# First full version of the embedding-gather, pairwise-dot and three-layer MLP kernel, hand-synchronised on five engines with a software-pipelined loop over tile pairs

A Trainium2 kernel in raw Bass, reviewed for correctness before it was run.

## The reference

~~~python
import numpy as np
import jax
import jax.numpy as jnp
def _softmax(x, axis=-1):
    return jax.nn.softmax(x, axis=axis)
def _gelu(x):
    return jax.nn.gelu(x, approximate=True)
def _silu(x):
    return jax.nn.silu(x)
def _sigmoid(x):
    return jax.nn.sigmoid(x)
def _layernorm(x, axis=-1, eps=1e-05):
    m = jnp.mean(x, axis=axis, keepdims=True)
    v = jnp.var(x, axis=axis, keepdims=True)
    return (x - m) / jnp.sqrt(v + eps)
def _scatter_add(tgt, idx, src, axis=0):
    return tgt.at[idx].add(src)
def _segment_sum(src, seg, n):
    return jax.ops.segment_sum(src, seg, n)
kernel_name = 'mk_dlrm_tower_d1_rec_r8_bbb537'
def setup_inputs(seed: int=0):
    np.random.seed(seed)
    _w = jnp.asarray
    def _rec_inputs():
        import jax
        import jax.numpy as jnp
        _tk = jax.random.key(seed)
        dense_ctx = jax.random.normal(jax.random.fold_in(_tk, 190), (2048, 16), jnp.float32)
        ids = jnp.stack([jax.random.randint(jax.random.fold_in(_tk, 200 + f), (2048,), 0, v, jnp.int32) for f, v in enumerate([1000, 12500, 125000, 1250, 1000, 1250, 1000, 1250, 1250, 12500, 12500, 12500, 1000, 12500, 1250, 12500, 12500, 1000, 1000, 1250, 12500, 1250, 1250, 1250, 1000, 1250, 1000])], axis=1)
        tbl_0 = 0.05 * jax.random.normal(jax.random.fold_in(_tk, 500 + 0), (1000, 128), jnp.float32)
        tbl_1 = 0.05 * jax.random.normal(jax.random.fold_in(_tk, 500 + 1), (12500, 128), jnp.float32)
        tbl_2 = 0.05 * jax.random.normal(jax.random.fold_in(_tk, 500 + 2), (125000, 128), jnp.float32)
        tbl_3 = 0.05 * jax.random.normal(jax.random.fold_in(_tk, 500 + 3), (1250, 128), jnp.float32)
        tbl_4 = 0.05 * jax.random.normal(jax.random.fold_in(_tk, 500 + 4), (1000, 128), jnp.float32)
        tbl_5 = 0.05 * jax.random.normal(jax.random.fold_in(_tk, 500 + 5), (1250, 128), jnp.float32)
        tbl_6 = 0.05 * jax.random.normal(jax.random.fold_in(_tk, 500 + 6), (1000, 128), jnp.float32)
        tbl_7 = 0.05 * jax.random.normal(jax.random.fold_in(_tk, 500 + 7), (1250, 128), jnp.float32)
        tbl_8 = 0.05 * jax.random.normal(jax.random.fold_in(_tk, 500 + 8), (1250, 128), jnp.float32)
        tbl_9 = 0.05 * jax.random.normal(jax.random.fold_in(_tk, 500 + 9), (12500, 128), jnp.float32)
        tbl_10 = 0.05 * jax.random.normal(jax.random.fold_in(_tk, 500 + 10), (12500, 128), jnp.float32)
        tbl_11 = 0.05 * jax.random.normal(jax.random.fold_in(_tk, 500 + 11), (12500, 128), jnp.float32)
        tbl_12 = 0.05 * jax.random.normal(jax.random.fold_in(_tk, 500 + 12), (1000, 128), jnp.float32)
        tbl_13 = 0.05 * jax.random.normal(jax.random.fold_in(_tk, 500 + 13), (12500, 128), jnp.float32)
        tbl_14 = 0.05 * jax.random.normal(jax.random.fold_in(_tk, 500 + 14), (1250, 128), jnp.float32)
        tbl_15 = 0.05 * jax.random.normal(jax.random.fold_in(_tk, 500 + 15), (12500, 128), jnp.float32)
        tbl_16 = 0.05 * jax.random.normal(jax.random.fold_in(_tk, 500 + 16), (12500, 128), jnp.float32)
        tbl_17 = 0.05 * jax.random.normal(jax.random.fold_in(_tk, 500 + 17), (1000, 128), jnp.float32)
        tbl_18 = 0.05 * jax.random.normal(jax.random.fold_in(_tk, 500 + 18), (1000, 128), jnp.float32)
        tbl_19 = 0.05 * jax.random.normal(jax.random.fold_in(_tk, 500 + 19), (1250, 128), jnp.float32)
        tbl_20 = 0.05 * jax.random.normal(jax.random.fold_in(_tk, 500 + 20), (12500, 128), jnp.float32)
        tbl_21 = 0.05 * jax.random.normal(jax.random.fold_in(_tk, 500 + 21), (1250, 128), jnp.float32)
        tbl_22 = 0.05 * jax.random.normal(jax.random.fold_in(_tk, 500 + 22), (1250, 128), jnp.float32)
        tbl_23 = 0.05 * jax.random.normal(jax.random.fold_in(_tk, 500 + 23), (1250, 128), jnp.float32)
        tbl_24 = 0.05 * jax.random.normal(jax.random.fold_in(_tk, 500 + 24), (1000, 128), jnp.float32)
        tbl_25 = 0.05 * jax.random.normal(jax.random.fold_in(_tk, 500 + 25), (1250, 128), jnp.float32)
        tbl_26 = 0.05 * jax.random.normal(jax.random.fold_in(_tk, 500 + 26), (1000, 128), jnp.float32)
        _rk = jax.random.fold_in(_tk, 7)
        W_top1 = 0.0521996 * jax.random.normal(jax.random.fold_in(_tk, 801), (367, 512), jnp.float32)
        W_top2 = 0.0441942 * jax.random.normal(jax.random.fold_in(_tk, 802), (512, 256), jnp.float32)
        W_top3 = 0.0625 * jax.random.normal(jax.random.fold_in(_tk, 803), (256, 1), jnp.float32)
        b_top1 = jnp.zeros((512,), jnp.float32)
        b_top2 = jnp.zeros((256,), jnp.float32)
        return (dense_ctx, ids, tbl_0, tbl_1, tbl_2, tbl_3, tbl_4, tbl_5, tbl_6, tbl_7, tbl_8, tbl_9, tbl_10, tbl_11, tbl_12, tbl_13, tbl_14, tbl_15, tbl_16, tbl_17, tbl_18, tbl_19, tbl_20, tbl_21, tbl_22, tbl_23, tbl_24, tbl_25, tbl_26, W_top1, b_top1, W_top2, b_top2, W_top3)
    dense_ctx, ids, tbl_0, tbl_1, tbl_2, tbl_3, tbl_4, tbl_5, tbl_6, tbl_7, tbl_8, tbl_9, tbl_10, tbl_11, tbl_12, tbl_13, tbl_14, tbl_15, tbl_16, tbl_17, tbl_18, tbl_19, tbl_20, tbl_21, tbl_22, tbl_23, tbl_24, tbl_25, tbl_26, W_top1, b_top1, W_top2, b_top2, W_top3 = _rec_inputs()
    def _L0_rec_setup():
        import jax, jax.numpy as jnp
        import numpy as np
        def _tri_indices(num_feas):
            return np.array([i * num_feas + j for j in range(1, num_feas) for i in range(j)], dtype=np.int32)
        key = jax.random.key(seed)
        batch, num_feas, embed_dim = (2048, 27, 128)
        inputs = jax.random.normal(key, (batch, num_feas, embed_dim), dtype=jnp.float32)
        return {'inputs': inputs, 'num_feas': num_feas}
    _L0_rec_all = _L0_rec_setup()
    _L0_rec_in = {k: v for k, v in _L0_rec_all.items() if k in ()}
    del _L0_rec_all
    return {'dense_ctx': dense_ctx, 'ids': ids, 'tbl_0': tbl_0, 'tbl_1': tbl_1, 'tbl_2': tbl_2, 'tbl_3': tbl_3, 'tbl_4': tbl_4, 'tbl_5': tbl_5, 'tbl_6': tbl_6, 'tbl_7': tbl_7, 'tbl_8': tbl_8, 'tbl_9': tbl_9, 'tbl_10': tbl_10, 'tbl_11': tbl_11, 'tbl_12': tbl_12, 'tbl_13': tbl_13, 'tbl_14': tbl_14, 'tbl_15': tbl_15, 'tbl_16': tbl_16, 'tbl_17': tbl_17, 'tbl_18': tbl_18, 'tbl_19': tbl_19, 'tbl_20': tbl_20, 'tbl_21': tbl_21, 'tbl_22': tbl_22, 'tbl_23': tbl_23, 'tbl_24': tbl_24, 'tbl_25': tbl_25, 'tbl_26': tbl_26, 'W_top1': W_top1, 'b_top1': b_top1, 'W_top2': W_top2, 'b_top2': b_top2, 'W_top3': W_top3}
def reference(dense_ctx, ids, tbl_0, tbl_1, tbl_2, tbl_3, tbl_4, tbl_5, tbl_6, tbl_7, tbl_8, tbl_9, tbl_10, tbl_11, tbl_12, tbl_13, tbl_14, tbl_15, tbl_16, tbl_17, tbl_18, tbl_19, tbl_20, tbl_21, tbl_22, tbl_23, tbl_24, tbl_25, tbl_26, W_top1, b_top1, W_top2, b_top2, W_top3):
    import jax
    import jax.numpy as jnp
    def _L0_rec_ref(inputs, num_feas):
        import jax, jax.numpy as jnp
        import numpy as np
        def _tri_indices(num_feas):
            return np.array([i * num_feas + j for j in range(1, num_feas) for i in range(j)], dtype=np.int32)
        dot = jnp.einsum('bnd,bmd->bnm', inputs, inputs)
        idx = jnp.asarray(_tri_indices(num_feas))
        flat = dot.reshape(inputs.shape[0], num_feas * num_feas)
        return flat[:, idx]
    e = jnp.stack([tbl_0[ids[:, 0]], tbl_1[ids[:, 1]], tbl_2[ids[:, 2]], tbl_3[ids[:, 3]], tbl_4[ids[:, 4]], tbl_5[ids[:, 5]], tbl_6[ids[:, 6]], tbl_7[ids[:, 7]], tbl_8[ids[:, 8]], tbl_9[ids[:, 9]], tbl_10[ids[:, 10]], tbl_11[ids[:, 11]], tbl_12[ids[:, 12]], tbl_13[ids[:, 13]], tbl_14[ids[:, 14]], tbl_15[ids[:, 15]], tbl_16[ids[:, 16]], tbl_17[ids[:, 17]], tbl_18[ids[:, 18]], tbl_19[ids[:, 19]], tbl_20[ids[:, 20]], tbl_21[ids[:, 21]], tbl_22[ids[:, 22]], tbl_23[ids[:, 23]], tbl_24[ids[:, 24]], tbl_25[ids[:, 25]], tbl_26[ids[:, 26]]], axis=1)
    z = _L0_rec_ref(e, 27)
    z = z.reshape(z.shape[0], -1)
    h = jnp.concatenate([z, dense_ctx], axis=1)
    h = jnp.maximum(h @ W_top1 + b_top1, 0.0)
    h = jnp.maximum(h @ W_top2 + b_top2, 0.0)
    y = h @ W_top3
    return y
_drawn_inputs = setup_inputs
def setup_inputs(seed=0):
    import zlib
    import numpy as np
    out = dict(_drawn_inputs(seed))
    spreads = {'b_top1': (0.0, 0.1), 'b_top2': (0.0, 0.1)}
    factors = {}
    for name, (base, spread) in spreads.items():
        noise = np.random.default_rng([zlib.crc32(name.encode()), seed]).standard_normal(out[name].shape)
        drawn = base * np.exp(spread * noise) if base else spread * noise
        out[name] = jnp.asarray(drawn.astype(out[name].dtype))
    for name, factor in factors.items():
        out[name] = (out[name] * factor).astype(out[name].dtype)
    return out
~~~

## The kernel

A first version; none has passed the check yet.

The kernel gathers 27 embedding rows per sample and transposes them on TensorE so that the embedding dimension lies on partitions. Each matmul then multiplies four samples against themselves, and only the diagonal blocks are kept. Those dot products go into a `dots` layout whose seven slots match a zero-padded `w1_sb`, so the triangular selection and the concatenation with the dense context become part of layer 1. Tiles run in pairs. Transposes of one tile interleave with products of the other and with the MLP of the previous pair, while VectorE and ScalarE share the PSUM evacuation.

~~~python
import concourse.bass as bass
from concourse import mybir
F32 = mybir.dt.float32
ALU = mybir.AluOpType
ACT = mybir.ActivationFunctionType
P = 128
QUAD = 32
NF = 27
D = 128
BATCH = 2048
TILES = BATCH // P
PAIRS = TILES // 2
CTX = 16
H1, H2 = 512, 256
C1, C2 = H1 // P, H2 // P
TG = 4
NTG = -(-NF // TG)
SG = 4
RG = 8
ROUNDS = P // (SG * RG)
NJ = NF - 1
JS = 7
def features_of(g):
    return list(range(TG * g, min(TG * g + TG, NF)))
def build(nc, dense_ctx, ids, tables, W1, b1, W2, b2, W3, out):
    ids_tiles = ids.rearrange("(p t) f -> p t f", t=TILES)
    ctx_tiles = dense_ctx.rearrange("(p t) c -> p t c", t=TILES)
    from contextlib import ExitStack
    stack = ExitStack()
    with stack:
        def sb(name, shape, dt=F32):
            return stack.enter_context(nc.sbuf_tensor(name, shape, dt))
        def ps(name, shape):
            return stack.enter_context(nc.psum_tensor(name, shape, F32))
        def sem(name):
            return stack.enter_context(nc.semaphore(name))
        ids_sb = [sb(f"ids_{h}", [P, NF], mybir.dt.int32) for h in range(2)]
        ctx_sb = [sb(f"ctx_{h}", [P, CTX]) for h in range(2)]
        rows = [sb(f"rows_{h}", [P, NF, D]) for h in range(2)]
        embT = [sb(f"embT_{h}", [P, P, QUAD]) for h in range(2)]
        dots = sb("dots", [P, JS, 2 * P])
        w1_sb = sb("w1_sb", [P, JS, H1])
        w2_sb = sb("w2_sb", [P, C1, H2])
        w3_sb = sb("w3_sb", [P, C2])
        b1_sb = sb("b1_sb", [P, C1])
        b2_sb = sb("b2_sb", [P, C2])
        h1_sb = sb("h1_sb", [P, C1, 2 * P])
        h2_sb = sb("h2_sb", [P, C2, 2 * P])
        y_sb = sb("y_sb", [P, TILES])
        ident = sb("ident", [P, P])
        pT = [ps(f"pT_{n}", [P, TG, P]) for n in range(2)]
        pG = [ps(f"pG_{n}", [P, RG, P]) for n in range(2)]
        pM = [ps(f"pM_{n}", [P, 2, 2 * P]) for n in range(2)]
        pY = pM[0][:, 1, 0:2]
        consts_loaded = sem("consts_loaded")
        w1_zeroed = sem("w1_zeroed")
        ident_steps = sem("ident_steps")
        zeroed = sem("zeroed")
        ids_loaded = [sem(f"ids_loaded_{h}") for h in range(2)]
        ctx_loaded = [sem(f"ctx_loaded_{h}") for h in range(2)]
        arrived = [[sem(f"arrived_{h}_{g}") for g in range(NTG)] for h in range(2)]
        rows_free = sem("rows_free")
        tiles_begun = sem("tiles_begun")
        transposed = sem("transposed")
        embT_v = sem("embT_v")
        embT_s = sem("embT_s")
        ctx_copied = sem("ctx_copied")
        multiplied = sem("multiplied")
        dots_v = sem("dots_v")
        dots_s = sem("dots_s")
        h1_summed = sem("h1_summed")
        h1_v, h1_s = sem("h1_v"), sem("h1_s")
        h2_summed = sem("h2_summed")
        h2_v, h2_s = sem("h2_v"), sem("h2_s")
        y_summed = sem("y_summed")
        y_copied = sem("y_copied")
        stored = sem("stored")
        N_CONSTS = (NF - 1) + 1 + 4
        block = stack.enter_context(nc.Block())
        @block.sync
        def _(sp):
            def load_tile(h, i):
                sp.dma_start(ids_sb[h][:, :], ids_tiles[:, 2 * i + h, :]).then_inc(ids_loaded[h], 16)
                sp.dma_start(ctx_sb[h][:, :], ctx_tiles[:, 2 * i + h, :]).then_inc(ctx_loaded[h], 16)
            for h in range(2):
                load_tile(h, 0)
            sp.dma_start(w2_sb[:, :, :], W2.rearrange("(c p) n -> p c n", p=P)).then_inc(consts_loaded, 16)
            sp.dma_start(w3_sb[:, :], W3.rearrange("(c p) o -> p (c o)", p=P),
                         allow_slow_non_contiguous=True).then_inc(consts_loaded, 16)
            sp.dma_start(b1_sb[:, :], b1.rearrange("(c p) -> p c", p=P),
                         allow_slow_non_contiguous=True).then_inc(consts_loaded, 16)
            sp.dma_start(b2_sb[:, :], b2.rearrange("(c p) -> p c", p=P),
                         allow_slow_non_contiguous=True).then_inc(consts_loaded, 16)
            with sp.Fori(1, PAIRS) as i:
                for h in range(2):
                    sp.wait_ge(transposed, 2 * NTG * i + NTG * (h - 1))
                    load_tile(h, i)
            sp.wait_ge(y_copied, PAIRS + 1)
            sp.dma_start(out.rearrange("(p t) o -> p (t o)", t=TILES), y_sb[:, :]).then_inc(stored, 16)
            sp.wait_ge(stored, 16)
        @block.gpsimd
        def _(pool):
            def gather_pair(i, first):
                for h in range(2):
                    if not first:
                        pool.wait_ge(transposed, 2 * NTG * i + NTG * (h - 1))
                        pool.sem_inc(rows_free, 1)
                    pool.wait_ge(ids_loaded[h], 16 * i + 16)
                    pool.sem_inc(tiles_begun, 1)
                    for g in range(NTG):
                        for f in features_of(g):
                            pool.indirect_dma_start(
                                rows[h][:, f, :], None, tables[f],
                                bass.IndirectOffsetOnAxis(ids_sb[h][:, f:f + 1], 0),
                            ).then_inc(arrived[h][g], 16)
            pool.memset(ident[:, :], 0.0).then_inc(ident_steps, 1)
            pool.wait_ge(ident_steps, 1)
            pool.affine_select(out=ident[:, :], in_=ident[:, :], compare_op=ALU.not_equal, fill=1.0,
                               base=0, pattern=[[-1, P]], channel_multiplier=1).then_inc(ident_steps, 1)
            gather_pair(0, True)
            with pool.Fori(1, PAIRS) as i:
                gather_pair(i, False)
        @block.tensor
        def _(pe):
            def transpose_group(h, g, i, first=False):
                n = NTG * h + g
                pe.wait_ge(arrived[h][g], 16 * len(features_of(g)) * (i + 1))
                if n >= 2 or not first:
                    pe.wait_ge((embT_v, embT_s)[n % 2], NTG * i + n // 2)
                for k, f in enumerate(features_of(g)):
                    last = nc.tensor.transpose(pT[n % 2][:, k, :], rows[h][:, f, :], ident[:, :])
                if g == NTG - 1:
                    pe.wait_ge(ctx_loaded[h], 16 * i + 16)
                    last = nc.tensor.transpose(pT[n % 2][0:CTX, TG - 1, :], ctx_sb[h][:, :], ident[:, :])
                last.then_inc(transposed, 1)
            def multiply_round(h, k, i, first=False):
                if k == 0:
                    pe.wait_ge(embT_v, NTG * i + (4, 7)[h])
                    pe.wait_ge(embT_s, NTG * i + (3, 7)[h])
                if not (first and k < 2):
                    pe.wait_ge(dots_v, 2 * ROUNDS * i + ROUNDS * h + k - 1)
                    pe.wait_ge(dots_s, 2 * ROUNDS * i + ROUNDS * h + k - 1)
                for n in range(RG):
                    s = SG * (RG * k + n)
                    last = nc.tensor.matmul(
                        pG[k % 2][:, n, 0:SG * NJ],
                        embT[h][:, s:s + SG, :].rearrange("p s f -> p (s f)"),
                        embT[h][:, s:s + SG, 1:NF], start=True, stop=True)
                last.then_inc(multiplied, 1)
            def layer1(i):
                pe.wait_ge(dots_v, 2 * ROUNDS * (i + 1))
                pe.wait_ge(dots_s, 2 * ROUNDS * (i + 1))
                pe.wait_ge(ctx_copied, 2 * i + 2)
                pe.wait_ge(y_copied, i + 1)
                for c in range(C1):
                    for s in range(JS):
                        last = nc.tensor.matmul(pM[c // 2][:, c % 2, :], w1_sb[:, s, P * c:P * c + P], dots[:, s, :],
                                                start=(s == 0), stop=(s == JS - 1))
                    if c % 2:
                        last.then_inc(h1_summed, 1)
            def layer2(i):
                pe.wait_ge(h1_s, 2 * i + 2)
                pe.wait_ge(h1_v, 2 * i + 2)
                for c in range(C2):
                    for k in range(C1):
                        last = nc.tensor.matmul(pM[c][:, 0, :], w2_sb[:, k, P * c:P * c + P], h1_sb[:, k, :],
                                                start=(k == 0), stop=(k == C1 - 1))
                    last.then_inc(h2_summed, 1)
            def layer3(i):
                pe.wait_ge(h2_s, i + 1)
                pe.wait_ge(h2_v, i + 1)
                for h in range(2):
                    for k in range(C2):
                        last = nc.tensor.matmul(pY[:, h:h + 1], h2_sb[:, k, P * h:P * h + P],
                                                w3_sb[:, k:k + 1], start=(k == 0), stop=(k == C2 - 1))
                last.then_inc(y_summed, 1)
            pe.wait_ge(ident_steps, 2)
            for g in range(NTG):
                transpose_group(0, g, 0, first=True)
            pe.wait_ge(zeroed, 3)
            for g in range(NTG):
                transpose_group(1, g, 0, first=True)
                if g < ROUNDS:
                    multiply_round(0, g, 0, first=True)
            pe.wait_ge(consts_loaded, 16 * N_CONSTS)
            with pe.Fori(1, PAIRS) as i:
                for g in range(NTG):
                    if g == 5:
                        layer2(i - 1)
                    if g == 6:
                        layer3(i - 1)
                    transpose_group(0, g, i)
                    if g < ROUNDS:
                        multiply_round(1, g, i - 1)
                    if g == 4:
                        layer1(i - 1)
                for g in range(NTG):
                    transpose_group(1, g, i)
                    if g < ROUNDS:
                        multiply_round(0, g, i)
            for g in range(ROUNDS):
                multiply_round(1, g, PAIRS - 1)
            layer1(PAIRS - 1)
            layer2(PAIRS - 1)
            layer3(PAIRS - 1)
        def copy_dots(copy, h, k, quadrants, done):
            for q in quadrants:
                for r in range(4):
                    j0, j1 = max(JS * r, 1), min(JS * r + JS, NF)
                    s0 = P * h + SG * RG * k + q
                    last = copy(
                        dots[QUAD * r:QUAD * r + QUAD, j0 - JS * r:j1 - JS * r, s0:s0 + SG * RG - SG + 1:SG]
                        .rearrange("p j n -> p n j"),
                        pG[k % 2][QUAD * q:QUAD * q + QUAD, :, NJ * q + j0 - 1:NJ * q + j1 - 1])
            last.then_inc(done, 1)
        def embT_of(h, g):
            f = features_of(g)
            return embT[h][:, :, f[0]:f[-1] + 1].rearrange("p s f -> p f s")
        @block.vector
        def _(dve):
            def copy_group(h, g, i):
                n = NTG * h + g
                if n % 2 == 0:
                    dve.wait_ge(transposed, 2 * NTG * i + n + 1)
                    if g == NTG - 1:
                        nc.vector.tensor_copy(dots[0:CTX, 0, P * h:P * h + P], pT[0][0:CTX, TG - 1, :])\
                            .then_inc(ctx_copied, 1)
                    nc.vector.tensor_copy(embT_of(h, g), pT[0][:, 0:len(features_of(g)), :]).then_inc(embT_v, 1)
            def copy_round(h, k, i):
                dve.wait_ge(multiplied, 2 * ROUNDS * i + ROUNDS * h + k + 1)
                copy_dots(nc.vector.tensor_copy, h, k, (0, 1), dots_v)
            def relu1(i):
                dve.wait_ge(h1_summed, 2 * i + 2)
                for c in (2, 3):
                    nc.vector.tensor_scalar(h1_sb[:, c, :], pM[1][:, c % 2, :], b1_sb[:, c:c + 1], 0.0, ALU.add, ALU.max)\
                        .then_inc(h1_v, 1)
            def relu2(i):
                dve.wait_ge(h2_summed, C2 * i + 2)
                nc.vector.tensor_scalar(h2_sb[:, 1, :], pM[1][:, 0, :], b2_sb[:, 1:2], 0.0, ALU.add, ALU.max)\
                    .then_inc(h2_v, 1)
            def copy_y(i):
                dve.wait_ge(y_summed, i + 1)
                nc.vector.tensor_copy(y_sb[:, bass.ds(2 * i, 2)], pY).then_inc(y_copied, 1)
            nc.vector.memset(w1_sb[:, :, :], 0.0).then_inc(w1_zeroed, 1)
            nc.vector.memset(embT[0][:, :, NF:QUAD], 0.0).then_inc(zeroed, 1)
            nc.vector.memset(embT[1][:, :, NF:QUAD], 0.0).then_inc(zeroed, 1)
            nc.vector.memset(dots[:, :, :], 0.0).then_inc(zeroed, 1)
            nc.vector.memset(y_sb[:, :], 0.0).then_inc(y_copied, 1)
            dve.wait_ge(zeroed, 3)
            for g in range(NTG):
                copy_group(0, g, 0)
            for g in range(NTG):
                copy_group(1, g, 0)
                if g < ROUNDS:
                    copy_round(0, g, 0)
            dve.wait_ge(consts_loaded, 16 * N_CONSTS)
            with dve.Fori(1, PAIRS) as i:
                for g in range(NTG):
                    if g == 5:
                        relu2(i - 1)
                    if g == 6:
                        copy_y(i - 1)
                    copy_group(0, g, i)
                    if g < ROUNDS:
                        copy_round(1, g, i - 1)
                    if g == 4:
                        relu1(i - 1)
                for g in range(NTG):
                    copy_group(1, g, i)
                    if g < ROUNDS:
                        copy_round(0, g, i)
            for g in range(ROUNDS):
                copy_round(1, g, PAIRS - 1)
            relu1(PAIRS - 1)
            relu2(PAIRS - 1)
            copy_y(PAIRS - 1)
        @block.scalar
        def _(act):
            def copy_group(h, g, i):
                n = NTG * h + g
                if n % 2 == 1:
                    act.wait_ge(transposed, 2 * NTG * i + n + 1)
                    if g == NTG - 1:
                        nc.scalar.copy(dots[0:CTX, 0, P * h:P * h + P], pT[1][0:CTX, TG - 1, :]).then_inc(ctx_copied, 1)
                    nc.scalar.copy(embT_of(h, g), pT[1][:, 0:len(features_of(g)), :]).then_inc(embT_s, 1)
            def copy_round(h, k, i):
                act.wait_ge(multiplied, 2 * ROUNDS * i + ROUNDS * h + k + 1)
                copy_dots(nc.scalar.copy, h, k, (2, 3), dots_s)
            def relu1(i):
                act.wait_ge(h1_summed, 2 * i + 1)
                for c in (0, 1):
                    nc.scalar.activation(h1_sb[:, c, :], pM[0][:, c, :], ACT.Relu, bias=b1_sb[:, c:c + 1]).then_inc(h1_s, 1)
            def relu2(i):
                act.wait_ge(h2_summed, C2 * i + 1)
                nc.scalar.activation(h2_sb[:, 0, :], pM[0][:, 0, :], ACT.Relu, bias=b2_sb[:, 0:1]).then_inc(h2_s, 1)
            act.wait_ge(w1_zeroed, 1)
            for j in range(1, NF):
                r, s, first = j // JS, j % JS, j * (j - 1) // 2
                act.dma_start(w1_sb[QUAD * r:QUAD * r + j, s, :], W1[first:first + j, :]).then_inc(consts_loaded, 16)
            act.dma_start(w1_sb[0:CTX, 0, :], W1[NF * (NF - 1) // 2:, :]).then_inc(consts_loaded, 16)
            act.wait_ge(zeroed, 3)
            for g in range(NTG):
                copy_group(0, g, 0)
            for g in range(NTG):
                copy_group(1, g, 0)
                if g < ROUNDS:
                    copy_round(0, g, 0)
            act.wait_ge(consts_loaded, 16 * N_CONSTS)
            with act.Fori(1, PAIRS) as i:
                for g in range(NTG):
                    if g == 5:
                        relu2(i - 1)
                    copy_group(0, g, i)
                    if g < ROUNDS:
                        copy_round(1, g, i - 1)
                    if g == 4:
                        relu1(i - 1)
                for g in range(NTG):
                    copy_group(1, g, i)
                    if g < ROUNDS:
                        copy_round(0, g, i)
            for g in range(ROUNDS):
                copy_round(1, g, PAIRS - 1)
            relu1(PAIRS - 1)
            relu2(PAIRS - 1)
_TABLES = [f"tbl_{f}" for f in range(NF)]
_INS = ["dense_ctx", "ids", *_TABLES, "W_top1", "b_top1", "W_top2", "b_top2", "W_top3"]
def kernel(**inputs):
    import numpy as _np
    import concourse.bacc as _bacc
    from concourse import mybir as _mybir
    from concourse.bass_utils import run_bass_kernel_spmd as _run
    nc = _bacc.Bacc("TRN2", target_bir_lowering=False, num_devices=1)
    arrays, aps = {}, {}
    for name in _INS:
        a = _np.ascontiguousarray(inputs[name])
        arrays[f"in_{name}_dram"] = a
        aps[name] = nc.dram_tensor(f"in_{name}_dram", a.shape, _mybir.dt.from_np(a.dtype), kind="ExternalInput").ap()
    out = nc.dram_tensor("out_0_dram", (BATCH, 1), _mybir.dt.float32, kind="ExternalOutput").ap()
    build(nc, aps["dense_ctx"], aps["ids"], [aps[t] for t in _TABLES], aps["W_top1"], aps["b_top1"],
          aps["W_top2"], aps["b_top2"], aps["W_top3"], out)
    r = _run(nc, [arrays], core_ids=[0])
    return r.results[0]["out_0_dram"]
~~~

## The check

The check is the build for the chip, then a run in the instruction-level simulator with its race detector on. The run must end, and the outputs must be finite and agree with the reference within bounds. The ways it can end:

A. it passes
B. a data race: two accesses to the same memory (SBUF, PSUM or DRAM) that nothing orders, a PSUM bank conflict among them
C. a semaphore race: a wait that different increments can meet, or an increment or clear that is not ordered with a wait and can change what the wait sees
D. deadlock or hang: instructions wait on each other for ever, whether the build finds the cycle, the simulator stops, or the run times out
E. NaN or inf turns up in an output or on the way
F. wrong values: finite, but they differ from the reference by more than the check allows
G. a read of memory that was never written or still holds another tile's data, or an access out of bounds
H. the build refuses the kernel: no space, an operand or instruction that the hardware rules do not allow, or a check of the builder such as low-precision accumulation
I. the chip stops the program with an error

## The review, before the run

**pT (one bank each).** Group n = 7h+g uses `pT[n % 2]`. VectorE reads even n and ScalarE odd n, seven copies each per trip. Reuse waits for `NTG * i + n // 2`, exactly the earlier copies from that buffer. At n = 0 of trip i this is 7i, the whole previous trip. The context transpose takes slot 3 of group 6, which holds three features. Its copy precedes the counted embT copy on the same in-order engine (n = 6 VectorE, n = 13 ScalarE).

**embT.** Columns 27..31 are zeroed and everyone waits for `zeroed` 3. Products wait for (4,7) VectorE and (3,7) ScalarE copies, matching the even/odd split. Overwriting `embT[h]` waits for `transposed`, raised after the last product that reads it in PE order.

**pG (two banks each).** Round R = 8i+4h+k reuses the buffer of R-2 and waits for R-1 on both `dots_v` and `dots_s`. VectorE reads partitions 0-63 and ScalarE 64-127 of the same bank at once. The Trainium skill's PSUM page puts collisions at bank × 32-partition quadrant, so this is legal. It fails only if the checker judges whole banks.

**dots.** Sample 32k+4n+q matches the step-4 slice. Feature j sits at quadrant j//7, slot j%7. Slot 0 of quadrant 0 (j = 0) is free for the context, and slot 6 of quadrant 3 stays zero. Engines write interleaved but disjoint columns. `layer1(i-1)` at g = 4 precedes transposes (0,6,i) and products (0,·,i), whose semaphores gate the next writes.

**ctx_copied** has two incrementing engines. `layer1(i)` needs 2i+2; VectorE's next increment needs a transpose after that wait, so it cannot stand in for ScalarE's.

**pM.** Layer 1 waits for `y_copied` i+1 (the memset supplies the first), freeing bank 0. Bank 1 was freed by `h2_v` in the previous layer 3. Layer 2 waits for both relu1 halves, layer 3 for both relu2 halves. Accumulation groups sharing a bank run one after another, so `start` clears no open sum.

**Gathers.** `2 * NTG * i + NTG * (h - 1)` equals 14(i-1)+7(h+1), so tile (h,i-1) is fully transposed before rows, ids or ctx are replaced. `arrived` waits for 64(i+1), or 48(i+1) for group 6. These are full totals, and next-trip gathers cannot start earlier. `rows_free` and `tiles_begun` are never waited on, which is harmless.

**Constants.** 26+1 DMAs from ScalarE plus 4 from SP give 31, and the wait is 496. The w1 DMAs wait for `w1_zeroed`. The identity's memset and select are separated by a wait.

**Deadlock.** At each step the copies that PE waits on come from earlier steps. Layers 1, 2 and 3 at g = 4, 5, 6 line up with relu1, relu2 and copy_y. The prologue and tail follow the same order. The final store waits for 9 = 1+8.

**Indices and numerics.** Row block j(j-1)/2 matches the reference order, and W1 rows 351..366 are the context. Rows f ≥ j meet zero weights. Output `y_sb[p, 2i+h]` is sample 16p+2i+h, matching `(p t)`. All arithmetic is fp32. Every byte read has been written; pG reads stop at column 104, the written width.

**Capacity.** SBUF is about 93 KB per partition. PSUM is 2+4+2 = 8 banks, exactly full. Semaphores number about 40.

**Least trust:** builder acceptance. The product matmul passes a `[128, 4, 26]` moving operand against a `[128, 104]` output. `W3.rearrange("(c p) o -> p (c o)")` merges a stride-128 dim with a size-1 dim. Many waits take loop-dependent values. None contradicts a stated rule. After that comes the race detector's granularity on interleaved strided writes and on shared pG banks.

A 62%, B 10%, C 3%, D 4%, E 1%, F 4%, G 3%, H 12%, I 1%

Forecast: A.

## The result

The version passed the check.

## Why

The version passed: it built, ended, raised no race and agreed with the reference. No earlier try and no run with a wait removed is shown, so what follows comes from reading the code. The slips named are not run.

**pG between PE and its two readers.** Round R = 8i + 4h + k uses `pG[k % 2]`, last read in round R-2. The wait `2 * ROUNDS * i + ROUNDS * h + k - 1` equals R-1, the count reached once rounds 0 to R-2 are copied. Both `dots_v` and `dots_s` are waited on, because each engine reads half the partitions. One less in the count would let PE write banks still being copied out.

**Two readers in one pG bank.** VectorE copies quadrants `(0, 1)` and ScalarE `(2, 3)`. The Trainium skill's PSUM page allows two engines in one bank when their 32-partition quadrants differ. Giving both engines one quadrant would break that.

**pT and embT.** Each trip has 14 groups, of which VectorE copies the 7 even ones and ScalarE the 7 odd ones. `NTG * i + n // 2` is therefore the exact number of earlier `embT` copies from that buffer. Tile 0 gives VectorE n = 0, 2, 4, 6 and ScalarE n = 1, 3, 5, hence `(4, 7)[h]` and `(3, 7)[h]`. With 3 in place of 4, products could start before features 24 to 26 were copied; the ScalarE count of 3 is already forced by the wait of transpose n = 7, which PE issues before those products. The next overwrite of `embT[h]` waits for a transpose that PE issues after the last product reading it.

**pM.** Layer 1 waits for `y_copied` i+1, and the `y_sb` memset supplies the first increment. PE runs `layer1(0)` before `layer3(0)`, and VectorE runs `copy_y(0)` only after `layer3(0)`. Without the memset's increment, `layer1(0)` would wait for a copy that depends on itself. The same chain orders the memset before `copy_y` writes `y_sb`. Layers 2 and 3 wait for both halves of the preceding relu. Each accumulation group in a bank ends before the next starts, so `start` clears no open sum.

**Gathered rows and ids.** `2 * NTG * i + NTG * (h - 1)` equals 14(i-1) + 7(h+1), the count when tile (h, i-1) is fully transposed. PE reaches it only after waiting on every `arrived[h][g]`, so the gathers that read the old ids have landed too. The `arrived` waits ask for full totals, 64(i+1), or 48(i+1) for group 6. No later gather can fill the count early, because it must first wait for `transposed`.

**dots and the zero padding.** `layer1(i - 1)` stands at g = 4. PE issues transpose (0, 6, i) and the products (0, ·, i) after it, and their semaphores gate the next writes. Feature j sits in quadrant j//7, slot j%7, and `w1_sb` is loaded to the same place with j rows. Rows f ≥ j meet zero weights, and slot 0 of quadrant 0 is left to the context. A missing memset of `w1_sb` would have exposed unwritten memory.

**Space.** PSUM takes 2 + 4 + 2 = 8 banks, SBUF about 93 KB per partition, semaphores 40.

The run does not show which waits are needed. `ctx_copied`, for one, looks implied by `embT_v` and `embT_s` on in-order engines. `rows_free` and `tiles_begun` are never waited on. Speed is not shown.

## On a chip

No chip run is shown. One assumption, VectorE and ScalarE reading different quadrants of one `pG` bank at once, rests on the Trainium skill's PSUM page, which reports such pairs as clean on trn2. Actual DMA timing, the accuracy of fp32 matmuls on the chip and speed are settled by nothing shown.

## The review in hindsight

The forecast was right. What decided it was counting instead of trusting the shape. Round R waits for R-1 on both semaphores, the even/odd split gives 4 and 3 copies after tile 0, and the gather wait rewrites to 14(i-1)+7(h+1). Those three counts close most of the reuse hazards. The accumulation groups in `pM` were also closed by their order in code.

The doubts given most weight, the `[128, 4, 26]` moving operand and the `W3` rearrange, were accepted by the build. The race detector likewise accepted the interleaved strided writes to `dots` and the shared `pG` banks.

Some places were left unworked, such as the reuse of `h1_sb` and `h2_sb`, which PE's order of the layers closes. The `y_sb` memset and the later `copy_y` write overlapping bytes on one engine, and the review used `y_copied` only for bank 0 and the final store. The same semaphore closes this too, through `layer1`, `layer3` and `y_summed`. "The prologue and tail follow the same order" was stated without counts, though it holds.

## What to carry to other kernels

In a hand-synchronised pipeline, number each use of a double buffer across trips and tiles, and compare the wait with the count at which the use two back has been released. When two engines share the evacuation of one buffer, count each engine's share separately and wait on both. If they read one PSUM bank at once, check that their partitions fall in different 32-partition quadrants. Where several DMAs share a semaphore, wait for the full total and check that no later DMA can start while the DMAs that the wait counts are still in flight.
